# Split load of the first input chunk over two DMA queues, with one fewer warm-up matmul

A Trainium2 kernel in raw Bass, reviewed for correctness before it was run.

## The reference

~~~python
import numpy as np
import jax
import jax.numpy as jnp
def _softmax(x, axis=-1):
    return jax.nn.softmax(x, axis=axis)
def _gelu(x):
    return jax.nn.gelu(x, approximate=True)
def _silu(x):
    return jax.nn.silu(x)
def _sigmoid(x):
    return jax.nn.sigmoid(x)
def _layernorm(x, axis=-1, eps=1e-05):
    m = jnp.mean(x, axis=axis, keepdims=True)
    v = jnp.var(x, axis=axis, keepdims=True)
    return (x - m) / jnp.sqrt(v + eps)
def _scatter_add(tgt, idx, src, axis=0):
    return tgt.at[idx].add(src)
def _segment_sum(src, seg, n):
    return jax.ops.segment_sum(src, seg, n)
kernel_name = 'mk_prb_d1_jaxref_r8_82943a'
def setup_inputs(seed: int=0):
    np.random.seed(seed)
    _w = jnp.asarray
    def _L0_attn_setup():
        import jax, jax.numpy as jnp
        import numpy as np
        EPS_RMS = 1.1920929e-07
        def rms_norm(x):
            ms = jnp.mean(jnp.square(x), axis=-1, keepdims=True)
            return x * jax.lax.rsqrt(ms + EPS_RMS)
        def parallel_prefix_matmul(M):
            B, T = (M.shape[0], M.shape[1])
            T_pad = 1 << (T - 1).bit_length()
            if T_pad != T:
                eye = jnp.broadcast_to(jnp.eye(2, dtype=M.dtype), (B, T_pad - T, M.shape[2], 2, 2))
                M = jnp.concatenate([M, eye], axis=1)
            S = M
            stride = 1
            while stride < T_pad:
                prod = jnp.matmul(S[:, stride:], S[:, :T_pad - stride])
                S = jnp.concatenate([S[:, :stride], prod], axis=1)
                stride *= 2
            return S[:, :T]
        key = jax.random.key(seed)
        k1, k2, k3, k4 = jax.random.split(key, 4)
        B, T, D, k = (4, 256, 128, 32)
        x = jax.random.normal(k1, (B, T, D), dtype=jnp.float32)
        W_m = jax.random.normal(k2, (k * 4, D), dtype=jnp.float32) / np.sqrt(D)
        v_vec = jax.random.normal(k3, (k, 2, 1), dtype=jnp.float32) * 0.02
        W_proj = jax.random.normal(k4, (D, k * 2), dtype=jnp.float32) / np.sqrt(k * 2)
        out_scale = jnp.ones((D,), dtype=jnp.float32)
        return {'x': x, 'W_m': W_m, 'v_vec': v_vec, 'W_proj': W_proj, 'out_scale': out_scale}
    _L0_attn_in = _L0_attn_setup()
    def _L0_ffn_setup():
        import jax, jax.numpy as jnp
        import numpy as np
        N_EMBD = 128
        N_STATE = 512
        key = jax.random.key(seed)
        k_x, k_w1, k_b1, k_w2, k_b2 = jax.random.split(key, 5)
        x = jax.random.normal(k_x, (4, 256, N_EMBD), dtype=jnp.float32)
        w1 = jax.random.normal(k_w1, (N_EMBD, N_STATE), dtype=jnp.float32) * (1.0 / np.sqrt(N_EMBD))
        b1 = jax.random.normal(k_b1, (N_STATE,), dtype=jnp.float32) * 0.02
        w2 = jax.random.normal(k_w2, (N_STATE, N_EMBD), dtype=jnp.float32) * (1.0 / np.sqrt(N_STATE))
        b2 = jax.random.normal(k_b2, (N_EMBD,), dtype=jnp.float32) * 0.02
        return {'x': x, 'w1': w1, 'b1': b1, 'w2': w2, 'b2': b2}
    _L0_ffn_in = _L0_ffn_setup()
    _d = {'L0_attn_x': _L0_attn_in['x'], 'L0_attn_W_m': _L0_attn_in['W_m'], 'L0_attn_v_vec': _L0_attn_in['v_vec'], 'L0_attn_W_proj': _L0_attn_in['W_proj'], 'L0_attn_out_scale': _L0_attn_in['out_scale'], 'L0_ffn_w1': _L0_ffn_in['w1'], 'L0_ffn_b1': _L0_ffn_in['b1'], 'L0_ffn_w2': _L0_ffn_in['w2'], 'L0_ffn_b2': _L0_ffn_in['b2']}
    _x0 = _d['L0_attn_x']
    _d['L0_attn_x'] = jax.random.normal(jax.random.fold_in(jax.random.key(seed), 1), (16, 256, 128), dtype=_x0.dtype)
    del _x0
    return _d
def reference(L0_attn_x, L0_attn_W_m, L0_attn_v_vec, L0_attn_W_proj, L0_attn_out_scale, L0_ffn_w1, L0_ffn_b1, L0_ffn_w2, L0_ffn_b2):
    def _L0_attn_ref(x, W_m, v_vec, W_proj, out_scale):
        import jax, jax.numpy as jnp
        import numpy as np
        EPS_RMS = 1.1920929e-07
        def rms_norm(x):
            ms = jnp.mean(jnp.square(x), axis=-1, keepdims=True)
            return x * jax.lax.rsqrt(ms + EPS_RMS)
        def parallel_prefix_matmul(M):
            B, T = (M.shape[0], M.shape[1])
            T_pad = 1 << (T - 1).bit_length()
            if T_pad != T:
                eye = jnp.broadcast_to(jnp.eye(2, dtype=M.dtype), (B, T_pad - T, M.shape[2], 2, 2))
                M = jnp.concatenate([M, eye], axis=1)
            S = M
            stride = 1
            while stride < T_pad:
                prod = jnp.matmul(S[:, stride:], S[:, :T_pad - stride])
                S = jnp.concatenate([S[:, :stride], prod], axis=1)
                stride *= 2
            return S[:, :T]
        B, T, D = x.shape
        k = v_vec.shape[0]
        residual = x
        xn = rms_norm(x)
        M = (xn @ W_m.T).reshape(B, T, k, 2, 2)
        norms = jnp.sqrt(jnp.sum(jnp.square(M), axis=(-2, -1), keepdims=True))
        M = M / jnp.maximum(norms, 1e-06)
        S = parallel_prefix_matmul(M)
        h = jnp.matmul(S, v_vec[None, None]).squeeze(-1)
        h = h.reshape(B, T, k * 2)
        out = h @ W_proj.T
        return residual + out_scale[None, None, :] * out
    def _L0_ffn_ref(x, w1, b1, w2, b2):
        import jax, jax.numpy as jnp
        import numpy as np
        N_EMBD = 128
        N_STATE = 512
        h = jax.nn.gelu(jnp.einsum('bse,eh->bsh', x, w1) + b1, approximate=False)
        return jnp.einsum('bsh,he->bse', h, w2) + b2
    x = L0_attn_x
    xn = _layernorm(x, axis=-1)
    x = x + _L0_attn_ref(xn, L0_attn_W_m, L0_attn_v_vec, L0_attn_W_proj, L0_attn_out_scale) + _L0_ffn_ref(xn, L0_ffn_w1, L0_ffn_b1, L0_ffn_w2, L0_ffn_b2)
    return x
_drawn_inputs = setup_inputs
def setup_inputs(seed=0):
    import zlib
    import numpy as np
    out = dict(_drawn_inputs(seed))
    spreads = {'L0_attn_out_scale': (1.0, 0.6)}
    factors = {'L0_attn_W_m': 8.0,
     'L0_attn_v_vec': 8.0,
     'L0_attn_W_proj': 8.0,
     'L0_ffn_b1': 8.0,
     'L0_ffn_b2': 5.83}
    for name, (base, spread) in spreads.items():
        noise = np.random.default_rng([zlib.crc32(name.encode()), seed]).standard_normal(out[name].shape)
        drawn = base * np.exp(spread * noise) if base else spread * noise
        out[name] = jnp.asarray(drawn.astype(out[name].dtype))
    for name, factor in factors.items():
        out[name] = (out[name] * factor).astype(out[name].dtype)
    return out
~~~

## The kernel before

This version passed the check below.

~~~python
import itertools
from contextlib import ExitStack
import concourse.bass as bass
from concourse import mybir
F32 = mybir.dt.float32
F32R = mybir.dt.float32r
ALU = mybir.AluOpType
ACT = mybir.ActivationFunctionType
LN_EPS = 1e-5
RMS_EPS = 1.1920929e-07
NORM_FLOOR = 1e-6
RSQRT_MAGIC = float(0x5F1FFFF9)
RSQRT_A, RSQRT_B = 0.703952253, 0.703952253 * 2.38924456
RSQRT_C = 1.5 + 3e-7
WARM_UP = 12
def block_kernel(nc, x, W_m, v_vec, W_proj, out_scale, w1, b1, w2, b2, out):
    B, T, D = x.shape
    K = v_vec.shape[0]
    NH = w1.shape[1]
    P = 128
    G = P // K
    NB = B // G
    NT = T // P
    NJ = NB * NT
    HC = NH // P
    IJ = 4
    CH = G * P
    L = 8
    S = T // L
    CT = P // L
    assert (P, G, NJ, D, NT) == (128, 4, 8, 128, 2) and K * G == P and S == 32
    x_v = x.rearrange("(g b) (h p) d -> b h p g d", g=G, p=P)
    out_v = out.rearrange("(g b) (h p) d -> b h p g d", g=G, p=P)
    ctx = ExitStack()
    with ctx:
        def sb(name, shape, dt=F32):
            return ctx.enter_context(nc.sbuf_tensor(name, shape, dt))
        def sem(name):
            return ctx.enter_context(nc.semaphore(name))
        ident = sb("ident", [P, P])
        wmT = sb("wmT", [P, IJ * K])
        w1_sb = sb("w1_sb", [P, NH])
        w1_hi = sb("w1_hi", [P, NH], F32R)
        w1_lo = sb("w1_lo", [P, NH], F32R)
        w2_sb = sb("w2_sb", [P, HC, D])
        b1_sb = sb("b1_sb", [P, HC])
        b2_sb = sb("b2_sb", [P, D])
        wp_rep = sb("wp_rep", [P, D])
        osc_sb = sb("osc_sb", [P, D])
        wp_bd = sb("wp_bd", [P, 2, D])
        v_sb = sb("v_sb", [P, 2])
        x_sb = sb("x_sb", [P, NJ, G, D])
        xn = sb("xn", [P, NJ, G, D])
        stats = sb("stats", [P, NJ, G, 6])
        mv = sb("mv", [P, NJ, G, 2])
        sd = sb("sd", [P, NJ, G])
        rstd = sb("rstd", [P, NJ, G])
        nmr = sb("nmr", [P, NJ, G])
        ms_a = sb("ms_a", [P, NJ, G])
        ms_b = sb("ms_b", [P, NJ, G])
        floor = sb("floor", [P, NJ, G])
        xT = sb("xT", [P, 4, CH])
        xT_hi = sb("xT_hi", [P, 4, CH], F32R)
        xT_lo = sb("xT_lo", [P, 4, CH], F32R)
        sq = sb("sq", [P, 2, G, IJ, K])
        sq2 = sb("sq2", [P, 2 * G, 2, K])
        nsq0 = sb("nsq0", [P, 2 * G, K])
        nsq = sb("nsq", [P, 2 * G, K])
        vv = sb("vv", [P, 2, 4 * G])
        lv = sb("lv", [P, 4, 4 * G])
        ry = sb("ry", [P, 2 * G, K])
        ry1 = sb("ry1", [P, 2 * G, K])
        ra = sb("ra", [P, 2 * G, K])
        rb = sb("rb", [P, 2 * G, K])
        winv = sb("winv", [P, 2, G, K])
        Mn = sb("Mn", [P, 2, IJ, G, K])
        MT = sb("MT", [P, NB, L, IJ, S])
        ST = sb("ST", [P, NB, L, 2, 2, S])
        PR = sb("PR", [P, 2, 2, 2, 2, S])
        CP = sb("CP", [P, 2, 2, 2, 2, S // 2])
        SEG2 = sb("SEG2", [P, 2, 2, 2, S // 2])
        SEG4 = sb("SEG4", [P, 2, 2, 2, S // 4])
        SEG8 = sb("SEG8", [P, 2, 2, 2, S // 8])
        HP = sb("HP", [P, 2, 2, 2, S // 2])
        HS = sb("HS", [P, NB, 2, S])
        h = sb("h", [P, NB, 2, T])
        hr = sb("hr", [P, NB, 2, T])
        g_sb = sb("g_sb", [P, HC, NJ, CH])
        ps = [ctx.enter_context(nc.psum_tensor(f"bank{i}", [P, CH], F32)) for i in range(8)]
        T_BANK, M_BANK, F_BANK, O_BANK = (0, 1), (2, 3), (4, 5), (6, 7, 0, 1, 2, 3, 6, 7)
        x_loaded = [sem(f"x_loaded{j}") for j in range(NJ)]
        wm_loaded, w1_loaded, w2_loaded = sem("wm_loaded"), sem("w1_loaded"), sem("w2_loaded")
        b1_loaded, b2_loaded, wp_loaded, v_loaded = sem("b1_loaded"), sem("b2_loaded"), sem("wp_loaded"), sem("v_loaded")
        out_stored = sem("out_stored")
        zeroed, ident_ready = sem("zeroed"), sem("ident_ready")
        bn_done, mv_ready, sd_ready = sem("bn_done"), sem("mv_ready"), sem("sd_ready")
        rstd_ready, nmr_ready, xn_ready = sem("rstd_ready"), sem("nmr_ready"), sem("xn_ready")
        xn_dve_ready = sem("xn_dve_ready")
        ms_step, floor_ready, resid_ready = sem("ms_step"), sem("floor_ready"), sem("resid_ready")
        resid_half = sem("resid_half")
        xT_done, xT_ready, hi_ready, lo_ready = sem("xT_done"), sem("xT_ready"), sem("hi_ready"), sem("lo_ready")
        m_done, sq_ready = sem("m_done"), sem("sq_ready")
        nsq_step, nsq_ready, rsqrt_step = sem("nsq_step"), sem("nsq_ready"), sem("rsqrt_step")
        winv_ready, mn_ready = sem("winv_ready"), sem("mn_ready")
        mt_done, mt_ready = sem("mt_done"), sem("mt_ready")
        prod_ready, state_ready = sem("prod_ready"), sem("state_ready")
        seg_step, h_ready = sem("seg_step"), sem("h_ready")
        f1_done, gelu_ready = sem("f1_done"), sem("gelu_ready")
        y_done, y_ready = sem("y_done"), sem("y_ready")
        w1hi_ready, w1_ready = sem("w1hi_ready"), sem("w1_ready")
        bd_zeroed, bd_ready = sem("bd_zeroed"), sem("bd_ready")
        hs_ready, hr_copied = sem("hs_ready"), sem("hr_copied")
        hr_moved = [sem(f"hr_moved{b}") for b in range(NB)]
        var_ready, last_h_ready = sem("var_ready"), sem("last_h_ready")
        start_ready, lp_ready = sem("start_ready"), sem("lp_ready")
        POOL_H = 2
        LN_RUNS = [slice(0, 1), slice(1, 2), slice(2, 4), slice(4, NJ)]
        RUN_OF = (0, 1, 2, 2, 3, 3, 3, 3)
        DVE_XN, POOL_XN = (0, 1, 2), (3, 4, 5, 6, 7)
        block = ctx.enter_context(nc.Block())
        def wait_xn(eng, j, g=G - 1):
            if j in DVE_XN:
                eng.wait_ge(xn_dve_ready, G * DVE_XN.index(j) + g + 1)
            else:
                eng.wait_ge(xn_ready, POOL_XN.index(j) + 1)
        def o_bank(j, g2):
            return ps[F_BANK[0] if (j, g2) == (NJ - 1, 1) else O_BANK[j]]
        def f_bank(j, c):
            return ps[(F_BANK + O_BANK[:2])[c] if j == 0 else F_BANK[c % 2]]
        def wait_h(eng, b):
            if b >= POOL_H:
                eng.wait_ge(last_h_ready, b - POOL_H + 1)
            else:
                eng.wait_ge(h_ready, b + 1)
        @block.sync
        def _(sp):
            for j in range(NJ):
                sp.dma_start(x_sb[:, j], x_v[j // NT, j % NT]).then_inc(x_loaded[j], 16)
                if j == 1:
                    sp.dma_start(wmT[:, :], W_m).then_inc(wm_loaded, 16)
                    sp.dma_start(w1_sb[:, :], w1).then_inc(w1_loaded, 16)
                if j == 3:
                    sp.dma_start(b1_sb[:, :], b1).then_inc(b1_loaded, 16)
            sp.dma_start(b2_sb[:, :], b2.rearrange("(a d) -> a d", a=1).broadcast_to([P, D])).then_inc(b2_loaded, 16)
            sp.dma_start(w2_sb[:, :, :], w2.rearrange("(c p) e -> p c e", p=P)).then_inc(w2_loaded, 16)
            sp.dma_start(osc_sb[:, :], out_scale.rearrange("(a d) -> a d", a=1).broadcast_to([P, D])
                         ).then_inc(wp_loaded, 16)
            for g in range(G):
                i, q = g // 2, g % 2
                sp.dma_start(wp_rep[g * K:(g + 1) * K, :], W_proj[:, i]).then_inc(wp_loaded, 16)
                sp.dma_start(v_sb[g * K:(g + 1) * K, :], v_vec.rearrange("k i a -> k (i a)")).then_inc(v_loaded, 16)
            def remap_h(b):
                wait_h(sp, b)
                sp.dma_start(hr[64:128, b, 0], h[0:64, b, 1]).then_inc(hr_moved[b], 16)
            def store(j):
                sp.wait_ge(y_ready, j + 1)
                sp.dma_start(out_v[j // NT, j % NT], x_sb[:, j]).then_inc(out_stored, 16)
            remap_h(0)
            remap_h(1)
            store(0)
            store(1)
            remap_h(2)
            remap_h(3)
            store(2)
            store(3)
            store(4)
            store(5)
            store(6)
            for half in range(2):
                gs = slice(2 * half, 2 * half + 2)
                sp.wait_ge(y_ready, NJ + half)
                sp.dma_start(out_v[(NJ - 1) // NT, (NJ - 1) % NT][:, gs], x_sb[:, NJ - 1, gs]).then_inc(out_stored, 16)
            sp.wait_ge(out_stored, 16 * (NJ + 1))
        @block.gpsimd
        def _(pool):
            nc.gpsimd.memset(ident[:, :], 0.0).then_inc(zeroed, 1)
            pool.wait_ge(zeroed, 1)
            nc.gpsimd.affine_select(out=ident[:, :], in_=ident[:, :], compare_op=ALU.not_equal, fill=1.0, base=0,
                                    pattern=[[-1, P]], channel_multiplier=1).then_inc(ident_ready, 1)
            nc.gpsimd.memset(wp_bd[:, :, :], 0.0).then_inc(bd_zeroed, 1)
            def floors(js, step):
                pool.wait_ge(rstd_ready, RUN_OF[js.start + 1] + 1)
                nc.gpsimd.tensor_tensor(ms_a[:, js], mv[:, js, :, 1], rstd[:, js], ALU.mult).then_inc(ms_step, 1)
                pool.wait_ge(ms_step, 2 * step + 1)
                nc.gpsimd.tensor_tensor(ms_b[:, js], ms_a[:, js], rstd[:, js], ALU.mult).then_inc(ms_step, 1)
                pool.wait_ge(ms_step, 2 * step + 2)
                nc.gpsimd.tensor_scalar(floor[:, js], ms_b[:, js], NORM_FLOOR * NORM_FLOOR,
                                        RMS_EPS * NORM_FLOOR * NORM_FLOOR, ALU.mult, ALU.add).then_inc(floor_ready, 1)
            def low_part(j):
                pool.wait_ge(xT_ready, j + 1)
                pool.wait_ge(hi_ready, j + 1)
                if j >= 4:
                    pool.wait_ge(f1_done, HC * (j - 3))
                nc.gpsimd.tensor_tensor(xT_lo[:, j % 4], xT[:, j % 4], xT_hi[:, j % 4].bitcast(F32),
                                        ALU.subtract).then_inc(lo_ready, 1)
            def normalise_x(j):
                pool.wait_ge(rstd_ready, RUN_OF[j] + 1)
                pool.wait_ge(nmr_ready, RUN_OF[j] + 1)
                for g in range(G):
                    last = nc.gpsimd.tensor_scalar(xn[:, j, g], x_sb[:, j, g], rstd[:, j, g:g + 1],
                                                   nmr[:, j, g:g + 1], ALU.mult, ALU.add)
                last.then_inc(xn_ready, 1)
            def residual(j):
                wait_xn(pool, j)
                nc.gpsimd.tensor_tensor(x_sb[:, j], x_sb[:, j], xn[:, j], ALU.add).then_inc(resid_half, 1)
            def add_b2(j):
                pool.wait_ge(resid_half, j + 1)
                nc.gpsimd.tensor_tensor(x_sb[:, j], x_sb[:, j], b2_sb[:, :].unsqueeze(1).broadcast_to([P, G, D]),
                                        ALU.add).then_inc(resid_ready, 1)
            def last_of_h(b):
                lp = MT[:, b].rearrange("p l a s -> p (l a s)").rearrange("p (c l r s) -> p c l r s", c=2, l=L, r=2)
                pool.wait_ge(start_ready, b + 1)
                for c in range(2):
                    nc.gpsimd.tensor_tensor(lp[:, c], ST[:, b, :, c],
                                            HS[:, b, c].unsqueeze(1).unsqueeze(1).broadcast_to([P, L, 2, S]),
                                            ALU.mult).then_inc(lp_ready, 1)
                pool.wait_ge(lp_ready, 2 * (b + 1))
                nc.gpsimd.tensor_tensor(h[:, b].rearrange("p i (c l) -> p l i c", l=L), lp[:, 0], lp[:, 1],
                                        ALU.add).then_inc(h_ready, 1)
            pool.wait_ge(w1hi_ready, 1)
            nc.gpsimd.tensor_tensor(w1_lo[:, :], w1_sb[:, :], w1_hi[:, :].bitcast(F32),
                                    ALU.subtract).then_inc(w1_ready, 1)
            low_part(0)
            low_part(1)
            normalise_x(3)
            floors(slice(0, 2), 0)
            floors(slice(2, 4), 1)
            low_part(2)
            low_part(3)
            residual(0)
            residual(1)
            normalise_x(4)
            normalise_x(5)
            floors(slice(4, NJ), 2)
            normalise_x(6)
            low_part(4)
            normalise_x(7)
            low_part(5)
            residual(2)
            last_of_h(0)
            low_part(6)
            low_part(7)
            pool.wait_ge(bd_zeroed, 1)
            pool.wait_ge(wp_loaded, 16 * (1 + G))
            for r in range(G):
                rows = slice(r * K, (r + 1) * K)
                if r == 0:
                    pool.wait_ge(lo_ready, NJ)
                else:
                    pool.wait_ge(bd_ready, r)
                nc.gpsimd.tensor_tensor(wp_bd[rows, r % 2], wp_rep[rows, :], osc_sb[rows, :],
                                        ALU.mult).then_inc(bd_ready, 1)
            pool.wait_ge(bd_ready, G)
            pool.wait_ge(b2_loaded, 16)
            add_b2(0)
            add_b2(1)
            for j in range(3, NJ):
                residual(j)
            last_of_h(1)
            for j in range(2, NJ):
                add_b2(j)
        @block.scalar
        def _(act):
            def std_dev(run):
                act.wait_ge(mv_ready, run + 1)
                js = LN_RUNS[run]
                nc.scalar.activation(sd[:, js], mv[:, js, :, 1], ACT.Sqrt, bias=LN_EPS).then_inc(sd_ready, 1)
            def take_xT(j):
                act.wait_ge(xT_done, j + 1)
                if j >= 4:
                    act.wait_ge(m_done, j - 3)
                    act.wait_ge(lo_ready, j - 3)
                nc.scalar.copy(xT[:, j % 4], ps[T_BANK[j % 2]][:, :]).then_inc(xT_ready, 1)
                if j >= 4:
                    act.wait_ge(f1_done, HC * (j - 3))
                nc.scalar.copy(xT_hi[:, j % 4], ps[T_BANK[j % 2]][:, :]).then_inc(hi_ready, 1)
            def squares(j):
                act.wait_ge(m_done, j + 1)
                if j >= 2:
                    act.wait_ge(nsq_step, 2 * (j // 2) - 1)
                nc.scalar.activation(sq[:, j % 2], ps[M_BANK[j % 2]][:, :], ACT.Square).then_inc(sq_ready, 1)
            def take_MT(j):
                lane = (j % NT) * CT
                act.wait_ge(mt_done, j + 1)
                src = ps[M_BANK[j % 2]][:, :].rearrange("p (a c l) -> p a l c", a=IJ, l=L)
                dst = MT[:, j // NT, :, :, lane:lane + CT].rearrange("p l a c -> p a l c")
                nc.scalar.copy(dst, src).then_inc(mt_ready, 1)
                nc.scalar.copy(ST[:, j // NT, 0, :, :, lane:lane + CT].rearrange("p c i s -> p i c s"),
                               ps[M_BANK[j % 2]][:, :].rearrange("p (i c s l) -> p i c s l", i=2, c=2, l=L)[:, :, :, :, 0]
                               ).then_inc(mt_ready, 1)
            def gelus(j, blocks=range(HC)):
                for c in blocks:
                    act.wait_ge(f1_done, HC * j + c + 1)
                    nc.scalar.activation(g_sb[:, c, j], f_bank(j, c)[:, :], ACT.Gelu,
                                         bias=b1_sb[:, c:c + 1]).then_inc(gelu_ready, 1)
            def remap_h(b):
                wait_h(act, b)
                act.dma_start(hr[0:64, b, 1], h[64:128, b, 0]).then_inc(hr_moved[b], 16)
                nc.scalar.copy(hr[0:64, b, 0], h[0:64, b, 0]).then_inc(hr_copied, 1)
                nc.scalar.copy(hr[64:128, b, 1], h[64:128, b, 1]).then_inc(hr_copied, 1)
            std_dev(0)
            act.wait_ge(w1_loaded, 16)
            nc.scalar.copy(w1_hi[:, :], w1_sb[:, :]).then_inc(w1hi_ready, 1)
            std_dev(1)
            take_xT(0)
            take_xT(1)
            std_dev(2)
            squares(0)
            squares(1)
            act.wait_ge(b1_loaded, 16)
            gelus(0)
            gelus(1, (0, 1))
            take_xT(2)
            take_xT(3)
            gelus(1, (2, 3))
            take_MT(0)
            gelus(2, (0,))
            take_MT(1)
            squares(2)
            gelus(2, (1,))
            squares(3)
            gelus(2, (2, 3))
            take_xT(4)
            gelus(3, (0,))
            take_xT(5)
            gelus(3, (1, 2))
            take_MT(2)
            gelus(3, (3,))
            take_MT(3)
            squares(4)
            squares(5)
            gelus(4, (0, 1))
            take_xT(6)
            take_xT(7)
            gelus(4, (2, 3))
            take_MT(4)
            gelus(5, (0,))
            take_MT(5)
            squares(6)
            gelus(5, (1,))
            squares(7)
            gelus(5, (2, 3))
            remap_h(0)
            take_MT(6)
            take_MT(7)
            gelus(6)
            gelus(7)
            remap_h(1)
            remap_h(2)
            remap_h(3)
        @block.tensor
        def _(pe):
            def transpose_x(j):
                if j >= 2:
                    pe.wait_ge(xT_ready, j - 1)
                    pe.wait_ge(hi_ready, j - 1)
                for g in range(G):
                    wait_xn(pe, j, g)
                    mm = nc.tensor.transpose(ps[T_BANK[j % 2]][:, g * P:(g + 1) * P], xn[:, j, g, :], ident[:, :])
                mm.then_inc(xT_done, 1)
            def matrices(j):
                pe.wait_ge(xT_ready, j + 1)
                if j == 0:
                    pe.wait_ge(wm_loaded, 16)
                if j >= 2:
                    pe.wait_ge(mt_ready, 2 * (j - 1))
                for g in range(G):
                    mm = nc.tensor.matmul(ps[M_BANK[j % 2]][:, g * P:(g + 1) * P], xT[:, j % 4, g * P:(g + 1) * P],
                                          wmT[:, :], start=True, stop=True)
                mm.then_inc(m_done, 1)
            def transpose_M(j):
                pe.wait_ge(mn_ready, j + 1)
                for a in range(IJ):
                    mm = nc.tensor.transpose(ps[M_BANK[j % 2]][:, a * P:(a + 1) * P], Mn[:, j % 2, a], ident[:, :])
                mm.then_inc(mt_done, 1)
            def ffn_in(j, blocks=range(HC)):
                if j == 0:
                    pe.wait_ge(w1_ready, 1)
                pe.wait_ge(hi_ready, j + 1)
                for c in blocks:
                    if j == 1 and c < 2:
                        pe.wait_ge(gelu_ready, c + 1)
                    elif j > 0:
                        pe.wait_ge(gelu_ready, HC * j + c - 1)
                    bank, cols = f_bank(j, c), slice(c * P, (c + 1) * P)
                    nc.tensor.matmul(bank[:, :], w1_hi[:, cols], xT_hi[:, j % 4], start=True, stop=False)
                    nc.tensor.matmul(bank[:, :], w1_lo[:, cols], xT_hi[:, j % 4], start=False, stop=False)
                    if c == 0:
                        pe.wait_ge(lo_ready, j + 1)
                    nc.tensor.matmul(bank[:, :], w1_hi[:, cols], xT_lo[:, j % 4], start=False,
                                     stop=True).then_inc(f1_done, 1)
            def ffn_out(j, blocks=range(HC)):
                if j == 0:
                    pe.wait_ge(w2_loaded, 16)
                if j == NJ - 1 and 0 in blocks:
                    pe.wait_ge(gelu_ready, HC * NJ)
                if j in (2, 3) and 0 in blocks:
                    pe.wait_ge(xT_ready, j + 5)
                    pe.wait_ge(hi_ready, j + 5)
                if j in (4, 5) and 0 in blocks:
                    pe.wait_ge(mt_ready, 2 * (j + 3))
                if j in (6, 7) and 0 in blocks:
                    pe.wait_ge(y_ready, j - 5)
                for c in blocks:
                    pe.wait_ge(gelu_ready, 3 if (j, c) == (0, 0) else HC * j + c + 1)
                    for g in range(G):
                        last = (j, c) == (NJ - 1, HC - 1)
                        first = c == 0 and (g == 0 or (g == 2 and j == NJ - 1))
                        mm = nc.tensor.matmul(o_bank(j, g // 2)[:, g * D:(g + 1) * D],
                                              g_sb[:, c, j, g * P:(g + 1) * P], w2_sb[:, c], start=first, stop=last,
                                              skip_group_check=True)
                        if last and g % 2 == 1:
                            mm.then_inc(y_done, 1)
            def project(j):
                b, tok = j // NT, slice((j % NT) * P, (j % NT + 1) * P)
                pe.wait_ge(hr_moved[b], 16 * 2)
                pe.wait_ge(hr_copied, 2 * (b + 1))
                if j == 0:
                    pe.wait_ge(bd_ready, G)
                for g2 in range(2):
                    mm = nc.tensor.matmul(o_bank(j, g2)[:, g2 * 2 * D:(g2 + 1) * 2 * D], hr[:, b, g2, tok],
                                          wp_bd[:, :, :], start=False, stop=(j < NJ - 1), skip_group_check=True)
                if j < NJ - 1:
                    mm.then_inc(y_done, 1)
            pe.wait_ge(ident_ready, 1)
            for _ in range(WARM_UP):
                nc.tensor.matmul(ps[F_BANK[0]][:, 0:P], ident[:, :], ident[:, :], start=True, stop=True)
            transpose_x(0)
            transpose_x(1)
            matrices(0)
            ffn_in(0, (0,))
            matrices(1)
            ffn_in(0, (1, 2))
            transpose_x(2)
            ffn_in(0, (3,))
            transpose_x(3)
            ffn_in(1, (0, 1))
            ffn_out(0, (0, 1))
            ffn_in(1, (2, 3))
            ffn_out(0, (2, 3))
            transpose_M(0)
            ffn_in(2, (0,))
            transpose_M(1)
            matrices(2)
            ffn_in(2, (1,))
            matrices(3)
            ffn_out(1, (0, 1))
            ffn_in(2, (2, 3))
            transpose_x(4)
            ffn_out(1, (2,))
            ffn_in(3, (0,))
            transpose_x(5)
            ffn_out(1, (3,))
            ffn_in(3, (1, 2))
            transpose_M(2)
            ffn_in(3, (3,))
            transpose_M(3)
            matrices(4)
            transpose_x(6)
            matrices(5)
            ffn_in(4, (0, 1))
            transpose_x(7)
            ffn_in(4, (2, 3))
            ffn_out(2)
            transpose_M(4)
            ffn_in(5, (0,))
            transpose_M(5)
            matrices(6)
            ffn_in(5, (1,))
            matrices(7)
            ffn_out(3, (0,))
            ffn_in(5, (2, 3))
            ffn_out(3, (1, 2, 3))
            project(0)
            project(1)
            transpose_M(6)
            transpose_M(7)
            ffn_in(6, (0, 1))
            ffn_out(4, (0, 1))
            ffn_in(6, (2, 3))
            ffn_out(4, (2, 3))
            ffn_in(7, (0, 1))
            ffn_out(5, (0, 1))
            ffn_in(7, (2, 3))
            ffn_out(5, (2, 3))
            ffn_out(6)
            project(2)
            project(3)
            ffn_out(7, (0, 1))
            project(4)
            project(5)
            ffn_out(7, (2,))
            project(6)
            project(7)
            ffn_out(7, (3,))
        @block.vector
        def _(dve):
            steps = {"seg": 0, "prod": 0, "state": 0, "rsqrt": 0}
            def counted(name, sem, ins):
                ins.then_inc(sem, 1)
                steps[name] += 1
                return steps[name]
            def nothing():
                pass
            def moments(run):
                chunks = range(LN_RUNS[run].start, LN_RUNS[run].stop)
                for j in chunks:
                    dve.wait_ge(x_loaded[j], 16)
                    for g in range(G):
                        nc.vector.bn_stats(stats[:, j, g], x_sb[:, j, g]).then_inc(bn_done, 1)
                        yield
                for j in chunks:
                    for g in range(G):
                        dve.wait_ge(bn_done, G * j + g + 1)
                        last = nc.vector.bn_aggr(mv[:, j, g], stats[:, j, g])
                        if (j, g) == (chunks[-1], G - 1):
                            last.then_inc(mv_ready, 1)
                        yield
            def layernorm_scale(run, between=nothing):
                js = LN_RUNS[run]
                dve.wait_ge(sd_ready, run + 1)
                nc.vector.reciprocal(rstd[:, js], sd[:, js]).then_inc(rstd_ready, 1)
                between()
                dve.wait_ge(rstd_ready, run + 1)
                nc.vector.scalar_tensor_tensor(nmr[:, js], mv[:, js, :, 0], -1.0, rstd[:, js],
                                               ALU.mult, ALU.mult).then_inc(nmr_ready, 1)
            def normalise_x(j, groups=range(G)):
                for g in groups:
                    nc.vector.tensor_scalar(xn[:, j, g], x_sb[:, j, g], rstd[:, j, g:g + 1], nmr[:, j, g:g + 1],
                                            ALU.mult, ALU.add).then_inc(xn_dve_ready, 1)
            def squared_norms(p, tick):
                s4 = sq[:, :, :, :, :].rearrange("p j g a k -> p (j g) a k")
                dve.wait_ge(sq_ready, 2 * p + 2)
                nc.vector.tensor_tensor(sq2[:, :, :, :], s4[:, :, 0:2], s4[:, :, 2:4], ALU.add).then_inc(nsq_step, 1)
                tick()
                dve.wait_ge(nsq_step, 2 * p + 1)
                nc.vector.tensor_tensor(nsq0[:, :, :], sq2[:, :, 0], sq2[:, :, 1], ALU.add).then_inc(nsq_step, 1)
                tick()
                dve.wait_ge(nsq_step, 2 * p + 2)
                dve.wait_ge(floor_ready, min(p, 2) + 1)
                fl = floor[:, 2 * p:2 * p + 2].rearrange("p j g -> p (j g)").unsqueeze(2).broadcast_to([P, 2 * G, K])
                nc.vector.tensor_tensor(nsq[:, :, :], nsq0[:, :, :], fl, ALU.max).then_inc(nsq_ready, 1)
                tick()
            def rsqrt(src, out, y0, y1, t0, t1, tick):
                n = counted("rsqrt", rsqrt_step, nc.vector.tensor_scalar(
                    y0.bitcast(mybir.dt.int32), src.bitcast(mybir.dt.int32), -0.5, RSQRT_MAGIC, ALU.mult, ALU.add))
                tick()
                for y, nxt, a, b in ((y0, y1, RSQRT_A, RSQRT_B), (y1, out, 0.5, RSQRT_C)):
                    dve.wait_ge(rsqrt_step, n)
                    n = counted("rsqrt", rsqrt_step,
                                nc.vector.scalar_tensor_tensor(t0, y, -a, y, ALU.mult, ALU.mult))
                    tick()
                    dve.wait_ge(rsqrt_step, n)
                    n = counted("rsqrt", rsqrt_step, nc.vector.tensor_tensor(t1, t0, src, ALU.mult))
                    tick()
                    dve.wait_ge(rsqrt_step, n)
                    last = nc.vector.scalar_tensor_tensor(nxt, t1, b, y, ALU.add, ALU.mult)
                    if nxt is y1:
                        n = counted("rsqrt", rsqrt_step, last)
                        tick()
                return last
            def inverse_norms(p, tick):
                dve.wait_ge(nsq_ready, p + 1)
                rsqrt(nsq[:, :, :], winv[:, :, :, :].rearrange("p j g k -> p (j g) k"), ry[:, :, :], ry1[:, :, :],
                      ra[:, :, :], rb[:, :, :], tick).then_inc(winv_ready, 1)
                tick()
            def late_scales(tick):
                js = slice(4, NJ)
                nc.vector.tensor_scalar(vv[:, 0], mv[:, js, :, 1].rearrange("p j g -> p (j g)"), LN_EPS, None,
                                        ALU.add).then_inc(var_ready, 1)
                tick()
                dve.wait_ge(var_ready, 1)
                rsqrt(vv[:, 0], rstd[:, js].rearrange("p j g -> p (j g)"), lv[:, 0], lv[:, 1], lv[:, 2], lv[:, 3],
                      tick).then_inc(rstd_ready, 1)
                tick()
                dve.wait_ge(rstd_ready, 4)
                nc.vector.scalar_tensor_tensor(nmr[:, js], mv[:, js, :, 0], -1.0, rstd[:, js],
                                               ALU.mult, ALU.mult).then_inc(nmr_ready, 1)
                tick()
            def normalise_M(p, tick):
                dve.wait_ge(winv_ready, p + 1)
                for j in (2 * p, 2 * p + 1):
                    if j >= 2:
                        dve.wait_ge(mt_done, j - 1)
                    src = ps[M_BANK[j % 2]][:, :].rearrange("p (g a k) -> p a g k", g=G, a=IJ)
                    w = winv[:, j % 2].unsqueeze(1).broadcast_to([P, IJ, G, K])
                    nc.vector.tensor_tensor(Mn[:, j % 2], src, w, ALU.mult).then_inc(mn_ready, 1)
                    tick()
            def compose(dst, tmp, later, earlier):
                n = dst.shape[-1]
                for k in range(2):
                    done = counted("seg", seg_step, nc.vector.tensor_tensor(
                        tmp[:, k, :, :, 0:n], later[:, k].unsqueeze(1).broadcast_to([P, 2, 2, n]),
                        earlier[:, :, k].unsqueeze(2).broadcast_to([P, 2, 2, n]), ALU.mult))
                    yield
                dve.wait_ge(seg_step, done)
                done = counted("seg", seg_step, nc.vector.tensor_tensor(dst, tmp[:, 0, :, :, 0:n],
                                                                        tmp[:, 1, :, :, 0:n], ALU.add))
                yield
                dve.wait_ge(seg_step, done)
            def carry(dst, tmp, mat, vec, final=None):
                n = dst.shape[-1]
                done = counted("seg", seg_step, nc.vector.tensor_tensor(
                    tmp[:, :, :, 0:n], mat, vec.unsqueeze(2).broadcast_to([P, 2, 2, n]), ALU.mult))
                yield
                dve.wait_ge(seg_step, done)
                last = nc.vector.tensor_tensor(dst, tmp[:, 0, :, 0:n], tmp[:, 1, :, 0:n], ALU.add)
                if final is None:
                    done = counted("seg", seg_step, last)
                    yield
                    dve.wait_ge(seg_step, done)
                else:
                    last.then_inc(start_ready, 1)
                    yield
                    dve.wait_ge(start_ready, final)
            def scan(b):
                dve.wait_ge(mt_ready, 2 * NT * (b + 1))
                for l in range(1, L):
                    pr = PR[:, b % 2]
                    m = MT[:, b, l].rearrange("p (i k) s -> p i (k s)", i=2)
                    st = ST[:, b, l - 1].rearrange("p c k s -> p c (k s)")
                    if l > 1:
                        dve.wait_ge(state_ready, state)
                    prod = counted("prod", prod_ready, nc.vector.tensor_tensor(
                        pr.rearrange("p i c k s -> p i c (k s)"), m.unsqueeze(2).broadcast_to([P, 2, 2, 2 * S]),
                        st.unsqueeze(1).broadcast_to([P, 2, 2, 2 * S]), ALU.mult))
                    yield
                    dve.wait_ge(prod_ready, prod)
                    state = counted("state", state_ready, nc.vector.tensor_tensor(
                        ST[:, b, l].rearrange("p c i s -> p i c s"), pr[:, :, :, 0], pr[:, :, :, 1], ALU.add))
                    yield
                tot, hs = ST[:, b, L - 1], HS[:, b]
                s2, s4, s8, cp, hp = SEG2[:, b % 2], SEG4[:, b % 2], SEG8[:, b % 2], CP[:, b % 2], HP[:, b % 2]
                dve.wait_ge(state_ready, state)
                yield from compose(s2, cp, tot[:, :, :, 1::2], tot[:, :, :, 0::2])
                yield from compose(s4, cp, s2[:, :, :, 1::2], s2[:, :, :, 0::2])
                yield from compose(s8, cp, s4[:, :, :, 1::2], s4[:, :, :, 0::2])
                if b == 0:
                    dve.wait_ge(hs_ready, 1)
                for q in range(S // 8 - 1):
                    yield from carry(hs[:, :, 8 * q + 8:8 * q + 9], hp, s8[:, :, :, q:q + 1],
                                     hs[:, :, 8 * q:8 * q + 1])
                yield from carry(hs[:, :, 4::8], hp, s4[:, :, :, 0::2], hs[:, :, 0::8])
                yield from carry(hs[:, :, 2::4], hp, s2[:, :, :, 0::2], hs[:, :, 0::4])
                yield from carry(hs[:, :, 1::2], hp, tot[:, :, :, 0::2], hs[:, :, 0::2], b + 1)
                if b < POOL_H:
                    return
                lp = MT[:, b].rearrange("p l a s -> p (l a s)").rearrange("p (c l r s) -> p c l r s", c=2, l=L, r=2)
                for c in range(2):
                    done = counted("seg", seg_step, nc.vector.tensor_tensor(
                        lp[:, c], ST[:, b, :, c],
                        hs[:, c].unsqueeze(1).unsqueeze(1).broadcast_to([P, L, 2, S]), ALU.mult))
                    yield
                dve.wait_ge(seg_step, done)
                nc.vector.tensor_tensor(h[:, b].rearrange("p i (c l) -> p l i c", l=L), lp[:, 0], lp[:, 1],
                                        ALU.add).then_inc(last_h_ready, 1)
                yield
            def last_output():
                for half in range(2):
                    gs, cols = slice(2 * half, 2 * half + 2), slice(2 * half * D, 2 * (half + 1) * D)
                    dve.wait_ge(y_done, NJ + half)
                    dve.wait_ge(resid_ready, NJ)
                    nc.vector.tensor_tensor(x_sb[:, NJ - 1, gs].rearrange("p g d -> p (g d)"),
                                            o_bank(NJ - 1, half)[:, cols],
                                            x_sb[:, NJ - 1, gs].rearrange("p g d -> p (g d)"),
                                            ALU.add).then_inc(y_ready, 1)
            def output(j):
                dve.wait_ge(y_done, j + 1)
                dve.wait_ge(resid_ready, j + 1)
                nc.vector.tensor_tensor(x_sb[:, j].rearrange("p g d -> p (g d)"), ps[O_BANK[j]][:, :],
                                        x_sb[:, j].rearrange("p g d -> p (g d)"), ALU.add).then_inc(y_ready, 1)
            def run_all(steps):
                for _ in steps:
                    pass
            moments_1 = moments(1)
            run_all(moments(0))
            run_all(itertools.islice(moments_1, G // 2))
            layernorm_scale(0, lambda: run_all(itertools.islice(moments_1, G // 2)))
            run_all(moments_1)
            dve.wait_ge(nmr_ready, 1)
            normalise_x(0, (0, 1))
            layernorm_scale(1, lambda: normalise_x(0, (2, 3)))
            dve.wait_ge(nmr_ready, 2)
            normalise_x(1)
            run_all(moments(2))
            layernorm_scale(2)
            dve.wait_ge(nmr_ready, 3)
            normalise_x(2)
            late = moments(3)
            def tick():
                next(late, None)
                next(late, None)
            squared_norms(0, tick)
            inverse_norms(0, tick)
            normalise_M(0, nothing)
            run_all(late)
            dve.wait_ge(mv_ready, 4)
            dve.wait_ge(v_loaded, 16 * G)
            nc.vector.tensor_copy(HS[:, :, :, 0], v_sb[:, :].unsqueeze(1).broadcast_to([P, NB, 2])).then_inc(hs_ready, 1)
            scans = [scan(b) for b in range(NB)]
            DONE = "done"
            OUT_AFTER = 4
            LATE_ALONE = 4
            TICKS = (11, 11, 11)
            def take(b, n):
                for _ in range(n):
                    next(scans[b], None)
            def alternate(n):
                for _ in range(n):
                    take(active[0], 1)
                    take(active[1], 1)
            def to_matrices(p, ticks):
                spent = [0, 0]
                def tick():
                    spent[0] += 1
                    if spent[0] * ticks // 11 > spent[1]:
                        spent[1] += 1
                        if p == 1 or next(scans[p - 2], DONE) is DONE:
                            take(p - 1, 1)
                squared_norms(p, tick)
                inverse_norms(p, tick)
                normalise_M(p, tick)
            ahead = iter(range(LATE_ALONE))
            late_scales(lambda: take(0, 1) if next(ahead, None) is None else None)
            to_matrices(1, TICKS[0])
            take(0, 6)
            active = (0, 1)
            alternate(4)
            to_matrices(2, TICKS[1])
            run_all(scans[0])
            take(1, 6)
            active = (1, 2)
            alternate(4)
            to_matrices(3, TICKS[2])
            run_all(scans[1])
            take(2, 2)
            active = (2, 3)
            alternate(OUT_AFTER)
            output(0)
            output(1)
            alternate(20)
            run_all(scans[2])
            run_all(scans[3])
            for j in range(2, NJ - 1):
                output(j)
            last_output()
_INS = ['L0_attn_x', 'L0_attn_W_m', 'L0_attn_v_vec', 'L0_attn_W_proj', 'L0_attn_out_scale',
        'L0_ffn_w1', 'L0_ffn_b1', 'L0_ffn_w2', 'L0_ffn_b2']
_OUTS = [((16, 256, 128), 'float32')]
def kernel(**inputs):
    import numpy as _np
    import concourse.bacc as _bacc
    from concourse import mybir as _mybir
    from concourse.bass_utils import run_bass_kernel_spmd as _run
    nc = _bacc.Bacc("TRN2", target_bir_lowering=False, num_devices=1)
    laid = dict(inputs)
    laid['L0_attn_W_m'] = _np.asarray(inputs['L0_attn_W_m']).reshape(32, 4, 128).transpose(2, 1, 0).reshape(128, 128)
    laid['L0_attn_W_proj'] = _np.asarray(inputs['L0_attn_W_proj']).reshape(128, 32, 2).transpose(1, 2, 0)
    laid['L0_ffn_b1'] = _np.asarray(inputs['L0_ffn_b1']).reshape(4, 128).T
    arrays, args = {}, []
    for name in _INS:
        a = _np.ascontiguousarray(laid[name])
        arrays[f"in_{name}_dram"] = a
        args.append(nc.dram_tensor(f"in_{name}_dram", a.shape, _mybir.dt.from_np(a.dtype), kind="ExternalInput").ap())
    for i, (shape, dtype) in enumerate(_OUTS):
        dt = _mybir.dt.from_np(_np.dtype(dtype))
        args.append(nc.dram_tensor(f"out_{i}_dram", shape, dt, kind="ExternalOutput").ap())
    block_kernel(nc, *args)
    r = _run(nc, [arrays], core_ids=[0])
    got = tuple(r.results[0][f"out_{i}_dram"] for i in range(len(_OUTS)))
    return got[0]
~~~

## The change

The first chunk of `x` gates the whole pipeline, so its load is cut into two halves. SP brings groups 0 and 1 on the new semaphore `x0_loaded`, and the Activation queue brings groups 2 and 3 on `x_loaded[0]`. The Vector engine starts `bn_stats` on the first half as soon as it lands and waits for the second half only at group 2. The PE warm-up is shortened by one matmul to match the earlier arrival of real work.

~~~diff
--- before.py
+++ after.py
@@ -11,9 +11,9 @@
 NORM_FLOOR = 1e-6
 RSQRT_MAGIC = float(0x5F1FFFF9)
 RSQRT_A, RSQRT_B = 0.703952253, 0.703952253 * 2.38924456
 RSQRT_C = 1.5 + 3e-7
-WARM_UP = 12
+WARM_UP = 11
 def block_kernel(nc, x, W_m, v_vec, W_proj, out_scale, w1, b1, w2, b2, out):
     B, T, D = x.shape
     K = v_vec.shape[0]
     NH = w1.shape[1]
@@ -88,8 +88,9 @@
         g_sb = sb("g_sb", [P, HC, NJ, CH])
         ps = [ctx.enter_context(nc.psum_tensor(f"bank{i}", [P, CH], F32)) for i in range(8)]
         T_BANK, M_BANK, F_BANK, O_BANK = (0, 1), (2, 3), (4, 5), (6, 7, 0, 1, 2, 3, 6, 7)
         x_loaded = [sem(f"x_loaded{j}") for j in range(NJ)]
+        x0_loaded = sem("x0_loaded")
         wm_loaded, w1_loaded, w2_loaded = sem("wm_loaded"), sem("w1_loaded"), sem("w2_loaded")
         b1_loaded, b2_loaded, wp_loaded, v_loaded = sem("b1_loaded"), sem("b2_loaded"), sem("wp_loaded"), sem("v_loaded")
         out_stored = sem("out_stored")
         zeroed, ident_ready = sem("zeroed"), sem("ident_ready")
@@ -133,10 +134,12 @@
             else:
                 eng.wait_ge(h_ready, b + 1)
         @block.sync
         def _(sp):
+            sp.dma_start(x_sb[:, 0, 0:2], x_v[0, 0][:, 0:2]).then_inc(x0_loaded, 16)
             for j in range(NJ):
-                sp.dma_start(x_sb[:, j], x_v[j // NT, j % NT]).then_inc(x_loaded[j], 16)
+                if j > 0:
+                    sp.dma_start(x_sb[:, j], x_v[j // NT, j % NT]).then_inc(x_loaded[j], 16)
                 if j == 1:
                     sp.dma_start(wmT[:, :], W_m).then_inc(wm_loaded, 16)
                     sp.dma_start(w1_sb[:, :], w1).then_inc(w1_loaded, 16)
                 if j == 3:
@@ -297,8 +300,9 @@
                 wait_h(act, b)
                 act.dma_start(hr[0:64, b, 1], h[64:128, b, 0]).then_inc(hr_moved[b], 16)
                 nc.scalar.copy(hr[0:64, b, 0], h[0:64, b, 0]).then_inc(hr_copied, 1)
                 nc.scalar.copy(hr[64:128, b, 1], h[64:128, b, 1]).then_inc(hr_copied, 1)
+            act.dma_start(x_sb[:, 0, 2:4], x_v[0, 0][:, 2:4]).then_inc(x_loaded[0], 16)
             std_dev(0)
             act.wait_ge(w1_loaded, 16)
             nc.scalar.copy(w1_hi[:, :], w1_sb[:, :]).then_inc(w1hi_ready, 1)
             std_dev(1)
@@ -504,10 +508,15 @@
                 pass
             def moments(run):
                 chunks = range(LN_RUNS[run].start, LN_RUNS[run].stop)
                 for j in chunks:
-                    dve.wait_ge(x_loaded[j], 16)
+                    if j > 0:
+                        dve.wait_ge(x_loaded[j], 16)
                     for g in range(G):
+                        if j == 0 and g == 0:
+                            dve.wait_ge(x0_loaded, 16)
+                        if j == 0 and g == 2:
+                            dve.wait_ge(x_loaded[0], 16)
                         nc.vector.bn_stats(stats[:, j, g], x_sb[:, j, g]).then_inc(bn_done, 1)
                         yield
                 for j in chunks:
                     for g in range(G):
~~~

## The check

The check is the build for the chip, then a run in the instruction-level simulator with its race detector on. The run must end, and the outputs must be finite and agree with the reference within bounds. The ways it can end:

A. it passes
B. a data race: two accesses to the same memory (SBUF, PSUM or DRAM) that nothing orders, a PSUM bank conflict among them
C. a semaphore race: a wait that different increments can meet, or an increment or clear that is not ordered with a wait and can change what the wait sees
D. deadlock or hang: instructions wait on each other for ever, whether the build finds the cycle, the simulator stops, or the run times out
E. NaN or inf turns up in an output or on the way
F. wrong values: finite, but they differ from the reference by more than the check allows
G. a read of memory that was never written or still holds another tile's data, or an access out of bounds
H. the build refuses the kernel: no space, an operand or instruction that the hardware rules do not allow, or a check of the builder such as low-precision accumulation
I. the chip stops the program with an error

## The review, before the run

**The two new DMAs.** SP issues `sp.dma_start(x_sb[:, 0, 0:2], x_v[0, 0][:, 0:2])`, and ACT issues `act.dma_start(x_sb[:, 0, 2:4], x_v[0, 0][:, 2:4])`.
- `x_v[0, 0]` has axes p, g, d, so `[:, 0:2]` slices groups. Both sides are [128, 2, 128] fp32.
- The destinations are bytes 0–1023 and 1024–2047 of chunk 0 in each partition. They are disjoint and together cover the chunk.
- The loop skips only j = 0 through `if j > 0`. The `wmT`, `w1` and `b1` loads still go out at j = 1 and j = 3.
- The store of chunk 7 already uses the same slice form on `out_v`, and `remap_h` already issues DMAs from ACT. The build therefore meets no new kind of operand.

**Semaphore counts.** `x0_loaded` gets one increment of 16 and is waited on at 16. `x_loaded[0]` also gets one increment of 16, now from ACT, and is waited on at 16. Two DMAs sharing one semaphore would have let partial completions mix, as the Trainium skill's page "DMA: Bandwidth & Descriptors" warns. Here each half has its own semaphore, so 16 can only mean that this half has landed. One more semaphore on top of several dozen is below the 256 on the core, of which some are reserved.

**Readers of chunk 0, the place that deserves the least trust.**
- `moments(0)` waits for `x0_loaded` at g = 0, which covers groups 0 and 1. It waits for `x_loaded[0]` at g = 2, which covers groups 2 and 3. Each wait precedes its `bn_stats` in the generator body, and `run_all(moments(0))` exhausts the generator before anything else is issued on DVE.
- `normalise_x(0, (0, 1))` and `normalise_x(0, (2, 3))` run later on the same engine, behind both waits.
- Pool's `residual(0)` reads and overwrites all of `x_sb[:, 0]`. It waits through `wait_xn(pool, 0)` for `xn_dve_ready >= 4`, that is, all four DVE normalisations, which follow both DMA waits.
- `add_b2(0)` follows `resid_half`, `output(0)` follows `resid_ready`, and `store(0)` follows `y_ready`. None of them relied on SP having issued the whole chunk.
- No other engine waits on `x_loaded[0]`.

**Other chunks.** Under `if j > 0`, chunks 1 to 7 keep `dve.wait_ge(x_loaded[j], 16)`. Run 0 is `slice(0, 1)`, so the j = 0 branch occurs in that run only. The `islice` interleaving of `moments_1` touches j = 1 alone. `bn_done` still receives one increment per group, so `G * j + g + 1` holds.

**Deadlock.** The ACT DMA is the first entry in its stream and has no wait in front of it. `std_dev(0)` then waits for `mv_ready`, which depends on that DMA already being issued. SP's first DMA has no wait either. No cycle arises.

**Warm-up.** `WARM_UP` only sets a loop count of matmuls into `ps[4][:, 0:P]`. They carry no semaphore increment and run after `ident_ready`. The first `ffn_in(0, (0,))` matmul overwrites the bank with `start=True` on the same engine. Eleven instead of twelve changes no value and no count.

**Other semaphores under shifted timing.** `hr_moved[b]` is waited on at its full 32, `wp_loaded` at 80, `v_loaded` at 64 and `out_stored` at 144 for nine stores. No wait uses a partial count of a shared DMA semaphore, so a different arrival order is harmless.

**Numerics and uninitialised reads.** The arithmetic is the same on the same data. Every byte of chunk 0 is written before its first read.

Chances: A 96%, B 1%, C 0.5%, D 0.5%, E 0.3%, F 0.5%, G 0.5%, H 0.5%, I 0.2%.
Forecast: A

## The result

The version passed the check.

## Which parts matter

Each of these was run through the same check:

- the change without its part at lines 137 to 138 (from `for j in range(NJ):`) of the kernel before: failed with a data race ("RaceCondition: Single-core race (core 0) / WRITE(x_sb) without proper synchronization with prior op WRITE(x_sb) that updates x_loaded0 to 16, but this WRITE only waited on x_loaded0 >= 0. Both are SDMA packets (numbered per (queue, engine) ring, over the whole run, in the order their producers registered them): prior is packets on HWDGE queue of SP (qSPDynamicHW) engines 0,1,2,3,4,5,6,7,8,9,10,11,12,13,14,15 (#0 on engine 0); current is packets on HWDGE queue of Activation (qActDynamicHW) engines 0,1,2,3,4,5,6,7,8,9,10,11,12,13,14,15 (#0 on engine 0): di")
- the change without its part at lines 301 to 301 (from `std_dev(0)`) of the kernel before: deadlocked ("DeadlockException: Deadlock detected! / simulate(): machine quiescent with 44 timeline(s) still parked — deadlock: /   core 0 I-110: parked on SemWait { wait: SyncWait { sync_type: semaphore, id: 151, ant_name: Some("w1hi_ready"), wait_mode: sem_ge_imm, wait_value: Some(1), wait_reg: None }, receive_overhead_ns: 35 }")
- the change without its part at lines 508 to 510 (from `dve.wait_ge(x_loaded[j], 16)`) of the kernel before: failed with a data race ("RaceCondition: Single-core race (core 0) / READ(x_sb) without proper synchronization with prior op WRITE(x_sb) that updates x0_loaded to 16, but this READ only waited on x0_loaded >= 0. The prior op is SDMA packets on HWDGE queue of SP (qSPDynamicHW) engines 0,1,2,3,4,5,6,7,8,9,10,11,12,13,14,15 (#0 on engine 0). / Prior Instruction I-52 :  SP DMACopy out=[dt.float32@x_sb_set:[[4096, 128], [128, 2], [1, 128]]] in=[dt.float32@in_L0_attn_x_dram_set:[[128, 128], [131072, 2], [1, 128]]] queue=qSPDynamicHW mode=Copy oob_is_err=True cce_op=AluOpType.bypass sin")

## Why

The change turns one load of chunk 0 into two loads on two queues. It holds because three parts agree: who writes each half, who announces it, and who waits for it. The SP, ACT and DVE parts of the change were each left out in one run, and each of those runs failed.

**Each byte of chunk 0 is loaded once.** SP writes groups 0 and 1 with `sp.dma_start(x_sb[:, 0, 0:2], ...)`. ACT writes groups 2 and 3 with `act.dma_start(x_sb[:, 0, 2:4], ...)`. The old full load is removed for that chunk by `if j > 0:`.

With SP's part left out (lines 137 to 138, the new half load and the guard together), SP again loads the whole of chunk 0 in one DMA, overlapping ACT's half. The detector reported a WRITE of `x_sb` against a prior WRITE that updates `x_loaded0`, one on the SP queue and one on the Activation queue. By the code, `x_loaded[0]` would then also receive 32 in all, and nothing would raise `x0_loaded`, so DVE would stop at `g == 0`. Neither effect was reported.

**The second half is really issued.** ACT starts its DMA before `std_dev(0)`, with no wait in front. With the ACT line left out, nothing increments `x_loaded[0]`.
- On DVE, `moments(0)` then stops at `g == 2`, before the `bn_aggr` that raises `mv_ready`.
- On ACT, `std_dev(0)` waits for `mv_ready`, and the `w1_hi` copy that raises `w1hi_ready` comes after it.
- On Pool, `pool.wait_ge(w1hi_ready, 1)` comes before `low_part(0)` and stays parked. It is the only wait on that semaphore in the code, and the tool printed a park on it.

This is a missing increment, not a cycle. Issuing ACT's DMA after `std_dev(0)` would make a real cycle with DVE by the same chain (not run).

**The reader waits for each half.** DVE waits for `x0_loaded` at `g == 0` and for `x_loaded[0]` at `g == 2`, each before the `bn_stats` that reads the half. With the old single `dve.wait_ge(x_loaded[j], 16)` restored, nothing waits for `x0_loaded`. The detector then reported a READ of `x_sb` that "only waited on x0_loaded >= 0". The prior write was SP's DMACopy, whose output pattern has two groups of 128.

**Later users follow through DVE.** `normalise_x(0, ...)` runs behind both waits on DVE. Pool's `residual(0)` waits for `xn_dve_ready` at 0 + 3 + 1 = 4. `add_b2(0)`, `output(0)` and `store(0)` follow through `resid_half`, `resid_ready` and `y_ready`.

**Counts stay exact.** Each half has its own semaphore, raised once by 16 and waited on at 16. One semaphore for both halves with a wait at 16 would be unsafe. The Trainium skill's "DMA: Bandwidth & Descriptors" says completions of two DMAs in flight can mix to fill the count (not run here).

**Warm-up.** The warm-up matmuls write bank 4 and raise no semaphore. The first `ffn_in` matmul there starts with `start=True` on the same engine, so eleven or twelve gives the same values. The full version passed with eleven.

**Not settled.** The run without the DVE part still had the old wait on `x_loaded[0]`, so a missing wait on `x_loaded[0]` was not tested (not run). SP's half load and the guard `if j > 0:` were removed together, so neither was tested alone (not run). Nothing printed shows whether the split or the shorter warm-up saves time.

## On a chip

The pass does not show that the split makes chunk 0 arrive sooner on a chip. The Trainium skill's "DMA: Bandwidth & Descriptors" says DMAs from SP and ACT run on the same 16 engines and interleave, so issuing from both saves only sequencer issue time. No chip run is shown.

## The review in hindsight

The forecast was right. The deciding step was the reader section: it found the waits on `x0_loaded` at g = 0 and on `x_loaded[0]` at g = 2, and saw that "Each wait precedes its `bn_stats` in the generator body". The run with the DVE part left out failed exactly there, with an unordered READ of SP's half.

Two other steps were also borne out. The review noted that "The loop skips only j = 0 through `if j > 0`" and that the destinations are disjoint; with the old full load back in place of SP's half load and the guard, the two writes race. It also noted that `std_dev(0)` depends on the ACT DMA "already being issued"; without that DMA the machine stops. Following the later users of chunk 0 through `xn_dve_ready >= 4` closed the Pool side, which never waits on `x0_loaded` or `x_loaded[0]` itself.

## What to carry to other kernels

When one load is split in two, check three things together: the old load is gone for that range, every half is issued ahead of any wait that depends on it, and the reader waits for each half before first touching it. Here, keeping the old load gave a write-write race, leaving out ACT's load gave a hang, and leaving out the reader's new waits gave a read-write race. Give each load in flight its own semaphore, or wait for the full count of all loads that share one, and follow the buffer's later users on other engines back to a wait that covers both halves.
